# A change to a kernel

A Trainium2 kernel in Tile for eight cores. Each change is traced through the code before it is run; then its result is given, and at the end why.

## The inputs

From the reference program:

~~~python
kernel_name = 'mk_macaron_d1_jaxref_r8_fa618f'
_drawn_inputs = setup_float32
def setup_float32(seed: int=0):
    np.random.seed(seed)
    _w = jnp.asarray
    def _L0_attn_setup():
        import jax, jax.numpy as jnp
        import numpy as np
        EMBED_DIM = 128
        NUM_HEADS = 16
        HEAD_DIM = EMBED_DIM // NUM_HEADS
        KERNEL_SIZE = 64
        B, L = (2, 256)
        key = jax.random.key(0)
        ks = jax.random.split(key, 6)
        x = jax.random.normal(ks[0], (B, L, EMBED_DIM), dtype=jnp.float32)
        qkv_w = jax.random.normal(ks[1], (EMBED_DIM, 3 * EMBED_DIM), dtype=jnp.float32) / np.sqrt(EMBED_DIM)
        qkv_b = jnp.zeros((3 * EMBED_DIM,), dtype=jnp.float32)
        out_w = jax.random.normal(ks[2], (EMBED_DIM, EMBED_DIM), dtype=jnp.float32) / np.sqrt(EMBED_DIM)
        out_b = jnp.zeros((EMBED_DIM,), dtype=jnp.float32)
        proj = jax.random.normal(ks[3], (NUM_HEADS, HEAD_DIM, KERNEL_SIZE), dtype=jnp.float32) / np.sqrt(HEAD_DIM)
        return {'x': x, 'qkv_w': qkv_w, 'qkv_b': qkv_b, 'out_w': out_w, 'out_b': out_b, 'proj': proj}
    _L0_attn_in = _L0_attn_setup()
    def _L0_ffn_setup():
        import jax, jax.numpy as jnp
        import numpy as np
        B, S, D, F, E = (8, 128, 128, 512, 8)
        EPS = 1e-05
        key = jax.random.key(0)
        ks = jax.random.split(key, 4)
        s = 0.02
        return {'input_features': jax.random.normal(ks[0], (B, S, D), jnp.float32), 'centroids': jax.random.normal(ks[1], (E, D), jnp.float32) * 0.1, 'ln_g': jnp.ones((E, D), jnp.float32), 'ln_b': jnp.zeros((E, D), jnp.float32), 'w1': jax.random.normal(ks[2], (E, D, F), jnp.float32) * s, 'b1': jnp.zeros((E, F), jnp.float32), 'w2': jax.random.normal(ks[3], (E, F, D), jnp.float32) * s, 'b2': jnp.zeros((E, D), jnp.float32)}
    _L0_ffn_in = _L0_ffn_setup()
    _d = {'L0_attn_x': _L0_attn_in['x'], 'L0_attn_qkv_w': _L0_attn_in['qkv_w'], 'L0_attn_qkv_b': _L0_attn_in['qkv_b'], 'L0_attn_out_w': _L0_attn_in['out_w'], 'L0_attn_out_b': _L0_attn_in['out_b'], 'L0_attn_proj': _L0_attn_in['proj'], 'L0_ffn_centroids': _L0_ffn_in['centroids'], 'L0_ffn_ln_g': _L0_ffn_in['ln_g'], 'L0_ffn_ln_b': _L0_ffn_in['ln_b'], 'L0_ffn_w1': _L0_ffn_in['w1'], 'L0_ffn_b1': _L0_ffn_in['b1'], 'L0_ffn_w2': _L0_ffn_in['w2'], 'L0_ffn_b2': _L0_ffn_in['b2']}
    _x0 = _d['L0_attn_x']
    _d['L0_attn_x'] = jax.random.normal(jax.random.fold_in(jax.random.key(0), 1), (2, 1024, 128), dtype=_x0.dtype)
    del _x0
    return _d
def setup_float32(seed=0):
    import zlib
    import numpy as np
    out = dict(_drawn_inputs(seed))
    spreads = {'L0_attn_qkv_b': (0.0, 0.1),
     'L0_attn_out_b': (0.0, 0.1),
     'L0_ffn_ln_g': (1.0, 0.6),
     'L0_ffn_ln_b': (0.0, 2.0),
     'L0_ffn_b1': (0.0, 0.558),
     'L0_ffn_b2': (0.0, 0.1)}
    factors = {}
    for name, (base, spread) in spreads.items():
        noise = np.random.default_rng([zlib.crc32(name.encode()), seed]).standard_normal(out[name].shape)
        drawn = base * np.exp(spread * noise) if base else spread * noise
        out[name] = jnp.asarray(drawn.astype(out[name].dtype))
    for name, factor in factors.items():
        out[name] = (out[name] * factor).astype(out[name].dtype)
    return out
def setup_inputs():
    return {k: jnp.asarray(v).astype(jnp.bfloat16) for k, v in setup_float32(0).items()}
~~~

## The kernel

This version passes the check below.

~~~python
from concourse import mybir
import concourse.bass as bass
BF = mybir.dt.bfloat16
F32 = mybir.dt.float32
A = mybir.AluOpType
AF = mybir.ActivationFunctionType
ET = mybir.EngineType
EPS = 1e-5
def input_shard_spec():
    return {"L0_attn_x": (None, ("core_a", "core_b", "hbm"), None)}
def kernel(tc, ins, outs):
    nc = tc.nc
    v, act, pe, pool, sp = nc.vector, nc.scalar, nc.tensor, nc.gpsimd, nc.sync
    out = outs[0]
    X = ins["L0_attn_x"]
    with (
        tc.sbuf_pool(name="c", bufs=1) as cp,
        tc.sbuf_pool(name="w", bufs=1) as wp,
        tc.sbuf_pool(name="h", bufs=4) as hp,
        tc.sbuf_pool(name="h2", bufs=6) as h2p,
        tc.sbuf_pool(name="s", bufs=2) as wk,
        tc.psum_pool(name="big", bufs=4) as pb,
        tc.psum_pool(name="acc", bufs=2) as pa,
        tc.psum_pool(name="tp", bufs=2) as pt,
        tc.manual_schedule(engines={ET.PE, ET.DVE, ET.Activation, ET.Pool}),
    ):
        def big():
            return pb.tile([128, 512], F32, name="big", tag="big")
        def warm(n):
            ps = big()
            for _ in range(n):
                pe.matmul(ps[:, 0:128], wz[:], wz[:], start=True, stop=True)
        x0 = wp.tile([128, 2, 128], BF, name="x0")
        sp.dma_start(out=x0[:], in_=X[:, :, :].rearrange("t p f -> p t f"))
        sm = wp.tile([24, 128], BF, name="sm")
        act.dma_start(out=sm[0:8, :], in_=ins["L0_ffn_ln_g"][:, :])
        act.dma_start(out=sm[16:24, :], in_=ins["L0_ffn_centroids"][:, :])
        sp.dma_start(out=sm[8:16, :], in_=ins["L0_ffn_ln_b"][:, :])
        b1r = wp.tile([8, 512], BF, name="b1r")
        sp.dma_start(out=b1r[:], in_=ins["L0_ffn_b1"][:, :])
        w1 = wp.tile([128, 8, 512], BF, name="w1")
        w2 = wp.tile([128, 8, 4, 128], BF, name="w2")
        qkvw = wp.tile([128, 384], BF, name="qkvw")
        def ldw(lo, hi):
            sp.dma_start(out=w1[:, lo:hi, :], in_=ins["L0_ffn_w1"][lo:hi, :, :].rearrange("e d f -> d e f"))
            sp.dma_start(out=w2[:, lo:hi, :, :], in_=ins["L0_ffn_w2"][lo:hi, :, :].rearrange("e (p c) d -> p e c d", c=4))
        ldw(0, 1)
        ldw(1, 2)
        sp.dma_start(out=qkvw[:], in_=ins["L0_attn_qkv_w"][:, :])
        ldw(2, 4)
        b2 = wp.tile([8, 128], BF, name="b2")
        sp.dma_start(out=b2[:], in_=ins["L0_ffn_b2"][:, :])
        proj = wp.tile([128, 64], BF, name="proj")
        sp.dma_start(out=proj[:], in_=ins["L0_attn_proj"][:, :, :].rearrange("h d m -> (h d) m"))
        ldw(4, 6)
        ldw(6, 8)
        qkvb = wp.tile([128, 384], BF, name="qkvb")
        sp.dma_start(out=qkvb[:], in_=ins["L0_attn_qkv_b"][:].rearrange("(o p) -> o p", o=1).to_broadcast([128, 384]))
        b1l = wp.tile([128, 4096], BF, name="b1l")
        sp.dma_start(out=b1l[:], in_=ins["L0_ffn_b1"][:, :].rearrange("(o e) f -> o (e f)", o=1).to_broadcast([128, 4096]))
        outw = wp.tile([128, 128], BF, name="outw")
        sp.dma_start(out=outw[:], in_=ins["L0_attn_out_w"][:, :])
        obr = wp.tile([128, 128], BF, name="obr")
        sp.dma_start(out=obr[:], in_=ins["L0_attn_out_b"][:].rearrange("(o p) -> o p", o=1).to_broadcast([128, 128]))
        act.preload_act_table_set("natural_log_exp_and_others")
        wz = cp.tile([128, 128], BF, name="wz")
        v.memset(wz[:], 0.0)
        ident = cp.tile([128, 128], BF, name="ident")
        v.memset(ident[:], 0.0)
        pool.affine_select(out=ident[:], in_=ident[:], compare_op=A.not_equal, fill=1.0, base=0,
                           pattern=[[-1, 128]], channel_multiplier=1)
        epst = cp.tile([128, 2], F32, name="epst")
        v.memset(epst[:, 0:1], EPS * EPS)
        v.memset(epst[:, 1:2], EPS)
        hm = cp.tile([128, 4, 4], BF, name="hm")
        v.memset(hm[:], 1.0)
        inv128 = cp.tile([128, 128], BF, name="inv128")
        v.memset(inv128[:], 1.0 / 16384)
        ones = cp.tile([128, 128], BF, name="ones")
        v.memset(ones[:], 1.0 / 128)
        zrow = cp.tile([128, 144], BF, name="zrow")
        v.memset(zrow[:], 0.0)
        pool.affine_select(out=hm[:], in_=hm[:], compare_op=A.is_ge, fill=0.0, base=0,
                           pattern=[[-32, 4], [-8, 4]], channel_multiplier=1)
        pool.affine_select(out=hm[:], in_=hm[:], compare_op=A.is_ge, fill=0.0, base=7,
                           pattern=[[32, 4], [8, 4]], channel_multiplier=-1)
        hm4 = wp.tile([128, 4], F32, name="hm4")
        v.tensor_reduce(hm4[:], hm[:].rearrange("p g j -> p j g"), mybir.AxisListType.X, A.add)
        smT = wp.tile([128, 24], F32, name="smT")
        smC = wp.tile([128, 8], BF, name="smC")
        Ch = wp.tile([128, 8], BF, name="Ch")
        Cl = wp.tile([128, 8], BF, name="Cl")
        b1f = wp.tile([128, 4, 8], F32, name="b1f")
        W1s = wp.tile([128, 8, 512], BF, name="W1s")
        cen = cp.tile([128, 128], BF, name="cen")
        Me = wp.tile([128, 8, 128], BF, name="Me")
        every = [wp.tile([128, 8, 144], BF, name=f"every{t}") for t in range(2)]
        alls = [wp.tile([128, 8, 128], BF, name=f"alls{t}") for t in range(2)]
        def wcols(w, e, c):
            return w[:, e, :].rearrange("p (j c) -> p c j", c=4)[:, c, :]
        class Ffn:
            def __init__(s, x, xo, plus1):
                s.x, s.xo, s.plus1 = x, xo, plus1
                w = lambda n, sh, dt=F32: wk.tile(sh, dt, name=n)
                s.st, s.mv = w("st", [128, 2, 6]), w("mv", [128, 2, 2])
                s.rr, s.vv = w("rr", [128, 2, 2]), w("vv", [128, 2])
                s.zb = w("zb", [128, 2, 128], BF)
                s.zT = [w(f"zT{t}", [128, 128], BF) for t in range(2)] if plus1 else w("zT", [128, 256], BF)
                s.nr, s.hr, s.hb = w("nr", [128, 2]), w("hr", [128, 2]), w("hb", [128, 2])
                s.base = w("base", [128, 2, 128])
                s.mx, s.al, s.ha = w("mx", [128, 2, 8]), w("al", [128, 2]), w("ha", [128, 2])
                s.sc, s.scb = w("sc", [128, 2, 8]), w("scb", [128, 2, 8], BF)
                s.ohT = w("ohT", [8, 2, 128], BF)
                s.cur = [s.base[:, t, :] for t in range(2)]
            def bn(s, t):
                v.bn_stats(s.st[:, t, :], s.x[:, t, :])
            def ag(s, t):
                v.bn_aggr(s.mv[:, t, :], s.st[:, t, :])
            def rstd(s, ts, k):
                r = s.rr[:, k, ts]
                act.activation(r, s.mv[:, ts, 1], AF.Ln, scale=1.0 + EPS if k == 0 else 1.0, bias=epst[:, k:k + 1])
                act.activation(r, r, AF.Exp, scale=-0.5)
            def z(s, t):
                v.tensor_scalar(s.zb[:, t, :], s.x[:, t, :], s.mv[:, t, 0:1], s.rr[:, 0, t:t + 1], A.subtract, A.mult)
            def zt(s, t):
                p = pt.tile([128, 128], BF, name="pz", tag="tp")
                pe.transpose(p[:], s.zb[:, t, :], ident[:])
                return p
            def pre(s, ts):
                v.tensor_scalar(s.vv[:, ts], s.mv[:, ts, 1], 1.0 + EPS, EPS * EPS, A.mult, A.add)
                v.tensor_scalar(s.hr[:, ts], s.rr[:, 1, ts], 0.5, 1.0, A.mult, A.add)
                v.scalar_tensor_tensor(s.hb[:, ts], s.mv[:, ts, 0], 0.5, s.rr[:, 1, ts], A.mult, A.mult)
                v.scalar_tensor_tensor(s.nr[:, ts], s.vv[:, ts], -1.0, s.rr[:, 0, ts], A.mult, A.mult)
                v.tensor_tensor(s.nr[:, ts], s.nr[:, ts], s.rr[:, 1, ts], A.mult)
            def mkbase(s, t):
                pool.tensor_scalar(s.base[:, t, :], s.x[:, t, :], s.hr[:, t:t + 1], s.hb[:, t:t + 1], A.mult, A.subtract)
            def aff(s, p, zt):
                pe.matmul(p, zt, Ch[:], start=True, stop=False)
                pe.matmul(p, zt, Cl[:], start=False, stop=True)
            def mxa(s, p, t):
                v.max(s.mx[:, t, :], p)
            def bias_a(s, ts):
                p = pt.tile([8, 2, 128], BF, name="poh", tag="tp")
                for t in range(ts.start, ts.stop):
                    pe.transpose(p[:, t, :], s.scb[:, t, :], ident[:])
                v.tensor_copy(s.ohT[:, ts, :], p[:, ts, :])
            def bias_b(s, ts):
                p = pt.tile([128, 2, 128], F32, name="pb2", tag="tp")
                for t in range(ts.start, ts.stop):
                    pe.matmul(p[:, t, :], s.ohT[:, t, :], b2[:], start=True, stop=True)
                for t in range(ts.start, ts.stop):
                    o = wk.tile([128, 128], F32, name="run", tag=f"run{t}")[:]
                    v.tensor_tensor(o, p[:, t, :], s.cur[t], A.add)
                    s.cur[t] = o
            def alpha(s, t):
                act.activation(s.al[:, t:t + 1], s.mx[:, t, 0:1], AF.Exp, scale=s.nr[:, t:t + 1])
            def sel1(s, ts):
                v.tensor_scalar(s.ha[:, ts], s.al[:, ts], 2.0, 2.0, A.mult, A.add)
                v.reciprocal(s.ha[:, ts], s.ha[:, ts])
            def sel2(s, p, t):
                v.tensor_scalar(s.sc[:, t, :], p, s.mx[:, t, 0:1], s.ha[:, t:t + 1], A.is_equal, A.mult)
            def select(s, ps, t, e):
                if e == 7:
                    o = s.xo[:, t, :]
                else:
                    o = wk.tile([128, 128], F32, name="run", tag=f"run{t}")[:]
                v.scalar_tensor_tensor(o, ps, s.sc[:, t, e:e + 1], s.cur[t], A.mult, A.add)
                s.cur[t] = o
        x2 = wp.tile([128, 2, 128], F32, name="x2")
        f1 = Ffn(x0, x2, False)
        B2 = slice(0, 2)
        for t in range(2):
            f1.bn(t)
        for t in range(2):
            f1.ag(t)
        f1.rstd(B2, 0)
        f1.rstd(B2, 1)
        v.tensor_scalar(cen[:], ident[:], 1.0, -1.0 / 128, A.mult, A.add)
        warm(27)
        psm = big()[:].bitcast(BF)[:, 0:24]
        pe.transpose(psm, sm[:], ident[0:24, 0:24])
        v.tensor_copy(smC[:], psm[:, 16:24])
        v.tensor_copy(smT[:], psm)
        warm(2)
        pcc = pa.tile([128, 8], F32, name="pcc", tag="acc")
        pe.matmul(pcc[:], cen[:], smC[:], start=True, stop=True)
        f1.z(0)
        f1.z(1)
        v.tensor_copy(Ch[:], pcc[:])
        v.tensor_tensor(Cl[:], pcc[:], Ch[:], A.subtract)
        warm(3)
        pzs = [f1.zt(t) for t in range(2)]
        pz2 = big()[:].bitcast(BF)
        for t in range(2):
            pe.transpose(pz2[:, 128 * t:128 * t + 128], f1.zb[:, t, :], ident[:])
        pb1 = big()[:].bitcast(BF)
        for c in range(4):
            pe.transpose(pb1[:, 8 * c:8 * c + 8], b1r[:].rearrange("e (j c) -> e c j", c=4)[:, c, :], ident[0:8, 0:8])
        xe = [wk.tile([128, 256], BF, name=f"xe{e}", tag=f"xe{e}") for e in range(8)]
        act.activation(xe[0][:], pz2[:, 0:256], AF.Identity, scale=smT[:, 0:1], bias=smT[:, 8:9])
        for t in range(2):
            v.tensor_copy(f1.zT[:, 128 * t:128 * t + 128], pzs[t][:])
        for e in range(2, 8):
            pool.tensor_scalar(xe[e][:], f1.zT[:], smT[:, e:e + 1], smT[:, 8 + e:9 + e], A.mult, A.add)
        v.tensor_copy(b1f[:].rearrange("p c e -> p (c e)"), pb1[:, 0:32])
        paff = pt.tile([128, 2, 8], F32, name="paff", tag="tp")
        for t in range(2):
            f1.aff(paff[:, t, :], f1.zT[:, 128 * t:128 * t + 128])
        f1.pre(B2)
        for t in range(2):
            f1.mkbase(t)
        for t in range(2):
            f1.mxa(paff[:, t, :], t)
        v.tensor_scalar(xe[1][:], f1.zT[:], smT[:, 1:2], smT[:, 9:10], A.mult, A.add)
        warm(4)
        hh = {}
        def up1(e, dve):
            h = hh[e] = hp.tile([128, 4, 256], BF, name="h")
            for k in range(2):
                ps = big()
                for cc in range(2):
                    pe.matmul(ps[:, cc * 256:(cc + 1) * 256], wcols(w1, e, 2 * k + cc), xe[e][:], start=True, stop=True)
                for cc in range(2):
                    c = 2 * k + cc
                    if c in dve:
                        v.tensor_scalar(h[:, c, :], ps[:, cc * 256:(cc + 1) * 256], b1f[:, c, e:e + 1], 0.0, A.add, A.max)
                    else:
                        act.activation(h[:, c, :], ps[:, cc * 256:(cc + 1) * 256], AF.Relu, bias=b1f[:, c, e:e + 1])
        def down1(e):
            ps = pt.tile([128, 2, 128], F32, name="accl", tag="tp") if e == 7 else pa.tile([128, 2, 128], F32, name="acc", tag="acc")
            for t in range(2):
                for c in range(4):
                    pe.matmul(ps[:, t, :], hh[e][:, c, t * 128:(t + 1) * 128], w2[:, e, c, :], start=(c == 0), stop=(c == 3))
            for t in range(2):
                f1.select(ps[:, t, :], t, e)
        DV = {0: (2,), 1: (0, 2), 2: (2,), 3: (2,), 4: (2,), 5: (2,), 6: (2,), 7: (2,)}
        for e in range(10):
            if e < 8:
                up1(e, DV[e])
            if e == 0:
                for t in range(2):
                    f1.alpha(t)
            if e == 1:
                f1.sel1(B2)
                for t in range(2):
                    f1.sel2(paff[:, t, :], t)
                v.tensor_copy(f1.scb[:], f1.sc[:])
            if e == 3:
                f1.bias_a(B2)
            if e == 4:
                f1.bias_b(B2)
            if e == 5:
                pw = pt.tile([128, 2, 128], F32, name="pw", tag="tp")
                for k in range(2):
                    sl = slice(128 * k, 128 * k + 128)
                    pe.matmul(pw[:, k, :], qkvw[:, sl], cen[:], start=True, stop=False)
                    pe.matmul(pw[:, k, :], qkvb[:, sl], inv128[:], start=False, stop=True)
                wT = wp.tile([128, 2, 128], BF, name="wT")
            if e >= 2:
                down1(e - 2)
        act.copy(wT[:], pw[:])
        tri = cp.tile([128, 128], BF, name="tri")
        pool.memset(tri[:], 1.0)
        pool.affine_select(out=tri[:], in_=tri[:], compare_op=A.is_ge, fill=0.0, base=0,
                           pattern=[[1, 128]], channel_multiplier=-1)
        bmask = cp.tile([128, 8, 2, 9], BF, name="bmask")
        pool.memset(bmask[:], 0.0)
        pool.memset(bmask[0:64, :, 0, :], 1.0)
        pool.memset(bmask[64:128, :, 1, :], 1.0)
        va = [cp.tile([128, 16, 9], BF, name=f"va{t}") for t in range(2)]
        for t in range(2):
            pool.memset(va[t][:], 1.0)
        tbl = cp.tile([128, 8, 8], F32, name="tbl")
        pool.memset(tbl[:], 0.0)
        for j in range(1, 8):
            pool.memset(tbl[:, j, 0:j], 1.0)
        wsel = cp.tile([128, 8], F32, name="wsel")
        pid = pool.partition_id()
        pool.tensor_copy(wsel[:], tbl[:].rearrange("p a b -> p (a b)")[:, bass.ds(pid * 8, 8)])
        cb = wp.tile([128, 8], F32, name="cb")
        pool.tensor_tensor(cb[:], smT[:, 8:16], smT[:, 0:8], A.subtract)
        g128 = wp.tile([128, 8], F32, name="g128")
        pool.tensor_scalar(g128[:], smT[:, 0:8], 128.0, None, A.mult)
        bd = wp.tile([128, 4, 64], BF, name="bd")
        pool.tensor_tensor(bd[:], proj[:].unsqueeze(1).to_broadcast([128, 4, 64]),
                           hm4[:].unsqueeze(2).to_broadcast([128, 4, 64]), A.mult)
        for e in range(8):
            pool.tensor_scalar(Me[:, e, :], ident[:], g128[:, e:e + 1], cb[:, e:e + 1], A.mult, A.add)
        wI = cp.tile([128, 8, 128], BF, name="wI")
        pool.tensor_tensor(wI[:], ident[:].unsqueeze(1).to_broadcast([128, 8, 128]),
                           wsel[:].unsqueeze(2).to_broadcast([128, 8, 128]), A.mult)
        fold_ps = {}
        def fold_mm(e, fill=0):
            ps = fold_ps[e] = big()
            for _ in range(fill):
                pe.matmul(ps[:, 0:128], wz[:], wz[:], start=True, stop=True)
            pe.matmul(ps[:], Me[:, e, :], w1[:, e, :], start=True, stop=False)
            pe.matmul(ps[:], ones[:], b1l[:, e * 512:(e + 1) * 512], start=False, stop=True)
        def fold_ev(e, on_act=True):
            (act.copy if on_act else v.tensor_copy)(W1s[:, e, :], fold_ps[e][:])
        wqk = wp.tile([128, 2, 1024], BF, name="wqk")
        wv = wp.tile([128, 128], BF, name="wv")
        wqk_ps = [big() for _ in range(4)]
        for k in range(2):
            for g in range(4):
                pe.matmul(wqk_ps[g][:, 256 * k:256 * k + 256], wT[32 * g:32 * g + 32, k, :],
                          bd[32 * g:32 * g + 32, :, :].rearrange("p h m -> p (h m)"), start=True, stop=True)
        pv = pt.tile([128, 128], F32, name="pv", tag="tp")
        pe.matmul(pv[:], cen[:], qkvw[:, 256:384], start=True, stop=False)
        pe.matmul(pv[:], inv128[:], qkvb[:, 256:384], start=False, stop=True)
        def wqk_ev(g, copy=act.copy):
            copy(wqk[:, :, 256 * g:256 * g + 256], wqk_ps[g][:].rearrange("p (k m) -> p k m", k=2))
        wqk_ev(0)
        wqk_ev(1)
        st = wk.tile([128, 2, 6], F32, name="ast")
        mv = wk.tile([128, 2, 2], F32, name="amv")
        rr = wk.tile([128, 2], F32, name="arr")
        zb = wk.tile([128, 2, 128], BF, name="azb")
        for t in range(2):
            v.bn_stats(st[:, t, :], x2[:, t, :])
        for t in range(2):
            v.bn_aggr(mv[:, t, :], st[:, t, :])
        act.activation(rr[:], mv[:, :, 1], AF.Ln, bias=epst[:, 1:2])
        act.activation(rr[:], rr[:], AF.Exp, scale=-0.5)
        wqk_ev(2)
        wqk_ev(3, v.tensor_copy)
        act.copy(wv[:], pv[:])
        warm(10)
        fold_mm(0)
        fold_ev(0)
        zT = [wk.tile([128, 128], BF, name=f"azT{t}") for t in range(2)]
        pzs = []
        for t in range(2):
            v.tensor_scalar(zb[:, t, :], x2[:, t, :], mv[:, t, 0:1], rr[:, t:t + 1], A.subtract, A.mult)
            p = pt.tile([128, 128], BF, name="pz", tag="tp")
            pe.transpose(p[:], zb[:, t, :], ident[:])
            pzs.append(p)
        for t in range(2):
            v.tensor_scalar(zT[t][:], pzs[t][:], 1.0, None, A.add)
        with tc.collective(replica_groups=[list(range(8))],
                           shared_outs=[every[0][:], every[1][:], alls[0][:], alls[1][:]], sems=4) as cc:
            def bcast(i, dst, src):
                inc = cc.remote_dma_broadcast_einops(dst[:], src, remote_sem=cc.sems[i], repeat="R p f -> S p R f")
                cc.wait_inc(cc.sems[i], inc, acquire=[dst[:]])
            kf = [wp.tile([128, 1024], BF, name=f"kf{t}") for t in range(2)]
            fT = [[wp.tile([128, 8, 128], BF, name=f"f{k}T{t}") for k in range(2)] for t in range(2)]
            send = [wp.tile([128, 144], BF, name=f"send{t}") for t in range(2)]
            bm = bmask[:].rearrange("p a b c -> p (a b c)")
            def relu(on_act, o, i):
                if on_act:
                    act.activation(o, i, AF.Relu)
                else:
                    v.tensor_scalar(o, i, 0.0, None, A.max)
            def values(t):
                p = pt.tile([128, 128], F32, name="pvv", tag="tp")
                pe.matmul(p[:], zT[t][:], wv[:], start=True, stop=True)
                v.tensor_copy(va[t][:, :, 0:8], p[:].rearrange("p (h d) -> p h d", d=8))
            def kfeat(t, j, on_act):
                ps = big()
                pe.matmul(ps[:], zT[t][:], wqk[:, 1, 512 * j:512 * j + 512], start=True, stop=True)
                relu(on_act, kf[t][:, 512 * j:512 * j + 512], ps[:])
            def qk(t, k, g, on_act):
                ps = big()
                for c in range(4):
                    p = 4 * g + c
                    pe.matmul(ps[:, c * 128:c * 128 + 128], wqk[:, k, p * 128:p * 128 + 128], zT[t][:], start=True, stop=True)
                relu(on_act, fT[t][k][:, 4 * g:4 * g + 4, :].rearrange("p a b -> p (a b)"), ps[:])
            def state(t):
                ps = pt.tile([128, 144], F32, name="psS", tag="tp")
                for p in range(8):
                    pe.matmul(ps[:, 18 * p:18 * p + 18], kf[t][:, 128 * p:128 * p + 128],
                              va[t][:, 2 * p:2 * p + 2, :].rearrange("p h d -> p (h d)"), start=True, stop=True)
                v.tensor_tensor(send[t][:], ps[:], bm, A.mult)
                bcast(t, every[t], send[t][:])
            po = {}
            def zero(t):
                po[t] = pa.tile([128, 16, 9], F32, name="po", tag="acc")
                pe.matmul(po[t][:].rearrange("p b c -> p (b c)"), zrow[:, 0:128], zrow[:], start=True, stop=False, skip_group_check=True)
            Ps = {}
            def scores(t, g):
                pss = [big(), big()]
                for k in range(4):
                    p = 4 * g + k
                    for hh_ in range(2):
                        sl = slice(64 * hh_, 64 * hh_ + 64)
                        pe.matmul(pss[hh_][:, 128 * k:128 * k + 128], fT[t][1][sl, p, :], fT[t][0][sl, p, :], start=True, stop=True)
                for hh_ in range(2):
                    ps = pss[hh_]
                    P = Ps[t, g, hh_] = wp.tile([128, 4, 128], BF, name=f"P{t}{g}{hh_}")
                    if hh_ == 0:
                        act.copy(P[:].rearrange("p a b -> p (a b)"), ps[:])
                        pool.affine_select(out=P[:], in_=P[:], compare_op=A.is_ge, fill=0.0, base=0,
                                           pattern=[[0, 4], [1, 128]], channel_multiplier=-1)
                    else:
                        v.tensor_tensor(P[:], ps[:].rearrange("p (a b) -> p a b", a=4),
                                        tri[:].unsqueeze(1).to_broadcast([128, 4, 128]), A.mult)
            def apply(t, g, hh_):
                P = Ps[t, g, hh_]
                for k in range(4):
                    h = 2 * (4 * g + k) + hh_
                    pe.matmul(po[t][:, h, :], P[:, k, :], va[t][:, h, :], start=False, stop=False, skip_group_check=True)
            pre = [wp.tile([128, 144], BF, name=f"pre{t}") for t in range(2)]
            def prefix(t, on_act):
                pp = pt.tile([128, 144], F32, name="pp", tag="tp")
                for r in range(8):
                    pe.matmul(pp[:], wI[:, r, :], every[t][:, r, :], start=(r == 0), stop=(r == 7))
                if on_act:
                    act.copy(pre[t][:], pp[:])
                else:
                    v.tensor_copy(pre[t][:], pp[:])
            rec = wk.tile([128, 2, 16], F32, name="rec")
            ctx = wk.tile([128, 2, 16, 8], BF, name="ctx")
            def inter_mm(t):
                for p in range(8):
                    pe.matmul(po[t][:, 2 * p:2 * p + 2, :].rearrange("p h d -> p (h d)"), fT[t][0][:, p, :],
                              pre[t][:, 18 * p:18 * p + 18], start=False, stop=True, skip_group_check=True)
            def normalise(t):
                v.tensor_scalar(rec[:, t, :], po[t][:, :, 8], 1e-6, None, A.add)
                v.reciprocal(rec[:, t, :], rec[:, t, :])
                v.tensor_tensor(ctx[:, t, :, :], po[t][:, :, 0:8], rec[:, t, :].unsqueeze(2).to_broadcast([128, 16, 8]), A.mult)
            x3 = wp.tile([128, 2, 128], F32, name="x3")
            cT = [wk.tile([128, 128], BF, name=f"cT{t}") for t in range(2)]
            def project_a(t):
                pc = pt.tile([128, 128], BF, name="pc", tag="tp")
                pe.transpose(pc[:], ctx[:, t, :, :].rearrange("p h d -> p (h d)"), ident[:])
                act.copy(cT[t][:], pc[:])
            def project_b(t):
                pj = pt.tile([128, 128], F32, name="pj", tag="tp")
                pe.matmul(pj[:], ones[:], obr[:], start=True, stop=False)
                pe.matmul(pj[:], cT[t][:], outw[:], start=False, stop=True)
                v.tensor_tensor(x3[:, t, :], pj[:], x2[:, t, :], A.add)
            x4 = wp.tile([128, 2, 128], BF, name="x4")
            f2 = Ffn(x3, x4, True)
            hs = {}
            def up2(t, e, on_act):
                ps = big()
                for c in range(4):
                    pe.matmul(ps[:, 128 * c:128 * c + 128], wcols(W1s, e, c), f2.zT[t][:], start=True, stop=True)
                hs[t, e] = h2p.tile([128, 4, 128], BF, name="h2")
                o = hs[t, e][:].rearrange("p a b -> p (a b)")
                if on_act:
                    act.activation(o, ps[:], AF.Relu, scale=1.0 / 128)
                else:
                    v.tensor_scalar(o, ps[:], 1.0 / 128, 0.0, A.mult, A.max)
            def down2(t, e):
                ps = pa.tile([128, 128], F32, name="acc", tag="acc")
                for c in range(4):
                    pe.matmul(ps[:], hs[t, e][:, c, :], w2[:, e, c, :], start=(c == 0), stop=(c == 3))
                f2.select(ps[:], t, e)
            pf = {}
            def route_a(t):
                pf[t] = pt.tile([128, 8], F32, name="paff", tag="tp")
                f2.aff(pf[t][:], f2.zT[t][:])
                f2.pre(slice(t, t + 1))
                f2.mkbase(t)
                f2.mxa(pf[t][:], t)
            def route_b(t):
                f2.sel1(slice(t, t + 1))
                f2.sel2(pf[t][:], t)
                v.tensor_copy(f2.scb[:, t, :], f2.sc[:, t, :])
            values(0)
            kfeat(0, 0, True)
            kfeat(0, 1, False)
            qk(0, 0, 0, True)
            qk(0, 1, 0, False)
            qk(0, 0, 1, True)
            qk(0, 1, 1, True)
            state(0)
            zero(0)
            zero(1)
            scores(0, 0)
            scores(0, 1)
            values(1)
            kfeat(1, 0, False)
            kfeat(1, 1, True)
            apply(0, 0, 1)
            qk(1, 0, 0, False)
            qk(1, 1, 0, True)
            apply(0, 1, 1)
            apply(0, 0, 0)
            qk(1, 0, 1, False)
            qk(1, 1, 1, True)
            apply(0, 1, 0)
            state(1)
            prefix(0, True)
            inter_mm(0)
            normalise(0)
            scores(1, 0)
            fold_mm(1)
            project_a(0)
            fold_ev(1)
            project_b(0)
            f2.bn(0)
            f2.ag(0)
            scores(1, 1)
            apply(1, 0, 1)
            apply(1, 0, 0)
            fold_mm(2)
            f2.rstd(slice(0, 1), 0)
            prefix(1, True)
            fold_ev(2)
            apply(1, 1, 1)
            fold_mm(3)
            f2.z(0)
            p0 = f2.zt(0)
            fold_ev(3, False)
            act.activation(f2.zT[0][:], p0[:], AF.Copy, bias=1.0)
            f2.rstd(slice(0, 1), 1)
            apply(1, 1, 0)
            inter_mm(1)
            normalise(1)
            def step(i):
                if i == 0:
                    route_a(0)
                    project_a(1)
                    f2.alpha(0)
                    fold_mm(4)
                    fold_ev(4, False)
                if i == 1:
                    project_b(1)
                    f2.bn(1)
                    f2.ag(1)
                    route_b(0)
                    f2.rstd(slice(1, 2), 0)
                    fold_mm(5)
                    fold_ev(5)
                if i == 2:
                    f2.z(1)
                    fold_mm(6)
                    fold_ev(6, False)
                    f2.rstd(slice(1, 2), 1)
                if i == 3:
                    pf["p1"] = f2.zt(1)
                    act.activation(f2.zT[1][:], pf["p1"][:], AF.Copy, bias=1.0)
                    fold_mm(7)
                    fold_ev(7)
                if i == 4:
                    f2.bias_a(slice(0, 1))
                if i == 5:
                    route_a(1)
                    f2.alpha(1)
                if i == 6:
                    f2.bias_b(slice(0, 1))
                if i == 7:
                    route_b(1)
                if i == 12:
                    f2.bias_a(slice(1, 2))
                if i == 14:
                    f2.bias_b(slice(1, 2))
            LAG = 3
            units = [(t, e) for t in range(2) for e in range(8)]
            odd = {(1, 1), (1, 4)}
            for i in range(16 + LAG):
                if i < 16:
                    up2(*units[i], units[i] not in odd)
                    step(i)
                if i >= LAG:
                    down2(*units[i - LAG])
                if i - LAG == 7:
                    bcast(2, alls[0], x4[:, 0, :])
            bcast(3, alls[1], x4[:, 1, :])
        o = [out[t, :, :].rearrange("(r p) f -> p r f", p=128) for t in range(2)]
        sp.dma_start(out=o[0], in_=alls[0][:])
        sp.dma_start(out=o[1][:, 0:4], in_=alls[1][:, 0:4])
        act.dma_start(out=o[1][:, 4:8], in_=alls[1][:, 4:8])
~~~

## The check

Each version is built for the chip and then run in the instruction-level simulator with its race detector on. The run must end, and the outputs must be finite and agree with the reference within bounds. A version can fail by a data race, a semaphore race, a deadlock, NaN or inf, wrong values, a read of memory that it has not written, or a refusal by the build. The simulator fills memory that was never written with NaN and refuses most reads of bytes that still belong to an earlier tile. Tile gives a tile its slot at its first write; tiles of one tag take their slots in the order in which the code first writes them, while other ready work may be reordered; a deadlock over slots is found when the kernel is built.

## Change 1, to the kernel above

~~~diff
--- before.py
+++ after.py
@@ -359,12 +359,16 @@
                 ps = big()
                 pe.matmul(ps[:], zT[t][:], wqk[:, 1, 512 * j:512 * j + 512], start=True, stop=True)
                 relu(on_act, kf[t][:, 512 * j:512 * j + 512], ps[:])
-            def qk(t, k, g, on_act):
+            def qk_mm(t, k, g):
                 ps = big()
                 for c in range(4):
                     p = 4 * g + c
                     pe.matmul(ps[:, c * 128:c * 128 + 128], wqk[:, k, p * 128:p * 128 + 128], zT[t][:], start=True, stop=True)
+                return ps
+            def qk_ev(t, k, g, ps, on_act):
                 relu(on_act, fT[t][k][:, 4 * g:4 * g + 4, :].rearrange("p a b -> p (a b)"), ps[:])
+            def qk(t, k, g, on_act):
+                qk_ev(t, k, g, qk_mm(t, k, g), on_act)
             def state(t):
                 ps = pt.tile([128, 144], F32, name="psS", tag="tp")
                 for p in range(8):
@@ -448,24 +452,35 @@
                     pe.matmul(ps[:], hs[t, e][:, c, :], w2[:, e, c, :], start=(c == 0), stop=(c == 3))
                 f2.select(ps[:], t, e)
             pf = {}
+            def route_pre(t):
+                ts = slice(t, t + 1)
+                r0, r1 = f2.rr[:, 0, ts], f2.rr[:, 1, ts]
+                pool.tensor_scalar(f2.vv[:, ts], f2.mv[:, t, 1:2], -1.0 - EPS, -EPS * EPS, A.mult, A.add)
+                pool.tensor_scalar(f2.nr[:, ts], f2.vv[:, ts], r0, r1, A.mult, A.mult)
+                pool.tensor_scalar(f2.hr[:, ts], r1, 0.5, 1.0, A.mult, A.add)
+                pool.tensor_scalar(f2.hb[:, ts], f2.mv[:, t, 0:1], 0.5, r1, A.mult, A.mult)
+                f2.mkbase(t)
+            affs = wk.tile([128, 2, 8], F32, name="affs")
             def route_a(t):
-                pf[t] = pt.tile([128, 8], F32, name="paff", tag="tp")
-                f2.aff(pf[t][:], f2.zT[t][:])
-                f2.pre(slice(t, t + 1))
-                f2.mkbase(t)
-                f2.mxa(pf[t][:], t)
+                p = pt.tile([128, 8], F32, name="paff", tag="tp")
+                f2.aff(p[:], f2.zT[t][:])
+                f2.mxa(p[:], t)
+                v.tensor_scalar(affs[:, t, :], p[:], f2.mx[:, t, 0:1], None, A.is_equal)
             def route_b(t):
-                f2.sel1(slice(t, t + 1))
-                f2.sel2(pf[t][:], t)
-                v.tensor_copy(f2.scb[:, t, :], f2.sc[:, t, :])
+                f2.alpha(t)
+                ts = slice(t, t + 1)
+                pool.tensor_scalar(f2.ha[:, ts], f2.al[:, ts], 2.0, 2.0, A.mult, A.add)
+                pool.tensor_tensor(f2.sc[:, t, :], affs[:, t, :], f2.ha[:, ts].to_broadcast([128, 8]), A.divide)
+                pool.tensor_copy(f2.scb[:, t, :], f2.sc[:, t, :])
             values(0)
             kfeat(0, 0, True)
             kfeat(0, 1, False)
             qk(0, 0, 0, True)
-            qk(0, 1, 0, False)
+            ps = qk_mm(0, 1, 0)
+            state(0)
+            qk_ev(0, 1, 0, ps, False)
             qk(0, 0, 1, True)
             qk(0, 1, 1, True)
-            state(0)
             zero(0)
             zero(1)
             scores(0, 0)
@@ -474,80 +489,81 @@
             kfeat(1, 0, False)
             kfeat(1, 1, True)
             apply(0, 0, 1)
+            prefix(0, True)
             qk(1, 0, 0, False)
             qk(1, 1, 0, True)
             apply(0, 1, 1)
             apply(0, 0, 0)
+            apply(0, 1, 0)
+            inter_mm(0)
+            normalise(0)
             qk(1, 0, 1, False)
             qk(1, 1, 1, True)
-            apply(0, 1, 0)
+            project_a(0)
             state(1)
-            prefix(0, True)
-            inter_mm(0)
-            normalise(0)
-            scores(1, 0)
-            fold_mm(1)
-            project_a(0)
-            fold_ev(1)
             project_b(0)
             f2.bn(0)
             f2.ag(0)
+            scores(1, 0)
+            f2.rstd(slice(0, 1), 0)
+            fold_mm(1)
+            f2.z(0)
             scores(1, 1)
-            apply(1, 0, 1)
-            apply(1, 0, 0)
-            fold_mm(2)
-            f2.rstd(slice(0, 1), 0)
-            prefix(1, True)
-            fold_ev(2)
-            apply(1, 1, 1)
-            fold_mm(3)
-            f2.z(0)
             p0 = f2.zt(0)
-            fold_ev(3, False)
+            fold_ev(1)
             act.activation(f2.zT[0][:], p0[:], AF.Copy, bias=1.0)
             f2.rstd(slice(0, 1), 1)
-            apply(1, 1, 0)
-            inter_mm(1)
-            normalise(1)
+            route_pre(0)
+            route_a(0)
             def step(i):
                 if i == 0:
-                    route_a(0)
+                    route_b(0)
+                    apply(1, 0, 1)
+                    apply(1, 1, 1)
+                    fold_mm(2)
+                    fold_ev(2, False)
+                    apply(1, 0, 0)
+                    apply(1, 1, 0)
+                if i == 1:
+                    prefix(1, True)
+                    fold_mm(3)
+                    fold_ev(3)
+                    inter_mm(1)
+                    normalise(1)
+                if i == 2:
                     project_a(1)
-                    f2.alpha(0)
                     fold_mm(4)
                     fold_ev(4, False)
-                if i == 1:
+                if i == 3:
                     project_b(1)
                     f2.bn(1)
                     f2.ag(1)
-                    route_b(0)
+                    fold_mm(5)
                     f2.rstd(slice(1, 2), 0)
-                    fold_mm(5)
                     fold_ev(5)
-                if i == 2:
+                if i == 4:
                     f2.z(1)
+                    f2.rstd(slice(1, 2), 1)
+                    route_pre(1)
                     fold_mm(6)
                     fold_ev(6, False)
-                    f2.rstd(slice(1, 2), 1)
-                if i == 3:
+                if i == 5:
                     pf["p1"] = f2.zt(1)
                     act.activation(f2.zT[1][:], pf["p1"][:], AF.Copy, bias=1.0)
                     fold_mm(7)
                     fold_ev(7)
-                if i == 4:
+                if i == 6:
+                    route_a(1)
+                    route_b(1)
+                if i == 7:
                     f2.bias_a(slice(0, 1))
-                if i == 5:
-                    route_a(1)
-                    f2.alpha(1)
-                if i == 6:
+                if i == 8:
                     f2.bias_b(slice(0, 1))
-                if i == 7:
-                    route_b(1)
                 if i == 12:
                     f2.bias_a(slice(1, 2))
                 if i == 14:
                     f2.bias_b(slice(1, 2))
-            LAG = 3
+            LAG = 2
             units = [(t, e) for t in range(2) for e in range(8)]
             odd = {(1, 1), (1, 4)}
             for i in range(16 + LAG):
~~~

### Trace

**Step 1. The hunks.**
- `qk` is split into `qk_mm` (one `big` tile, four matmuls) and `qk_ev` (relu into `fT`).
- `route_pre` is new: five Pool ops on `vv`, `nr`, `hr`, `hb`, `base`. `affs` is a new `[128, 2, 8]` F32 tile. `route_a` keeps an equality mask in place of the PSUM tile. `route_b` takes `alpha` and computes `ha`, `sc`, `scb` on Pool, with `A.divide`.
- `state(0)` moves between `qk_mm(0, 1, 0)` and its evacuation.
- `prefix(0)`, `inter_mm(0)`, `normalise(0)` and `project_a(0)` move earlier; the `apply(1, …)` calls, `prefix(1)` and `inter_mm(1)` move into `step(0)` and `step(1)`.
- The `step` table is renumbered, and `LAG` goes from 3 to 2.

**Step 2. Does `state(0)` have its inputs, and can the held `big` tile block it?** It reads `kf[0]`, written by `kfeat(0, 0, True)` and `kfeat(0, 1, False)`, and `va[0]`, written by `values(0)` plus the Pool memset of the ones. All precede it. Its PSUM is a `tp` tile. The `big` writers so far are kfeat, kfeat, qk, qk_mm: four tiles for four slots. The next, `qk(0, 0, 1)`, takes the first kfeat's slot, released by an ACT relu already queued. DVE runs the `send[0]` multiply and then `qk_ev`. That multiply needs only matmuls issued after `qk_mm`, with no need of `qk_ev`. No cycle. `scores(0, 0)` reads `fT[0][1]` after `qk_ev` wrote it.

**Step 3. Does `prefix(0)` now wait on something that waits on it?** It reads `every[0]`, filled by `bcast(0, …)`, whose `cc.wait_inc(cc.sems[i], inc, acquire=[dst[:]])` precedes it in code. Each core sends `send[0]` before its own `prefix(0)`, so the cross-core wait is satisfied without any later instruction. `state(1)` still follows on every core and needs only sends number 0. `cc.sems[0]` to `[3]` are still used once each, in the order 0, 1, 2, 3. The send and the receive buffers of the two broadcasts differ. Which queue carries the wait is inside the library and not printed; in either case the wait needs only sends already made.

**Step 4. Is the accumulation in `po` still whole?** For `po[0]`: `zero(0)` with `start=True`, then `apply(0,0,1)`, `(0,1,1)`, `(0,0,0)`, `(0,1,0)`, then `inter_mm(0)`, then `normalise(0)`. All four applies precede the read. For `po[1]`: `zero(1)`, then in `step(0)` the pairs (0,1), (1,1), (0,0), (1,0), and in `step(1)` `inter_mm(1)` and `normalise(1)`. Could a later start flag clear these bits? The Trainium skill's PSUM page says `first_mm` clears one bank's bits over the written quadrants. `po[0]` and `po[1]` have separate banks, and `prefix` writes a `tp` bank, so the partial sums stand. `inter_mm(0)` reads both halves of `fT[0][0]`, written by the early `qk(0, 0, …)` calls.

**Step 5. The `acc` slots with `LAG = 2`.** The first `down2(0, 0)` is at i=2 and takes `po[0]`'s slot, last read by `normalise(0)` before the loop. At i=3 `down2(0, 1)` takes `po[1]`'s slot, last read by `normalise(1)` at i=1. Both releases precede on PE and DVE. `h2` has six slots and at most three tiles live.

**Step 6. `W1s` by trip.** `up2` runs before `step(i)`. i=0 needs `W1s[0]` (folded long before); i=1 needs `fold_ev(1)`, before the loop; i=2 needs fold 2, in `step(0)`; i=4 needs fold 4, in `step(2)`; i=7 needs fold 7, in `step(5)`. Each is written one trip or more ahead.

**Step 7. Token half 1.** `zT[1]` is written in `step(5)`; `up2(1, 0)` is at i=8. `x3[:, 1]` comes in `step(3)`, `rstd` index 0 there, `z(1)` in `step(4)`, index 1 in `step(4)` before `route_pre(1)`. `sc[:, 1]` is issued in `step(6)`, and `down2(1, 0)` at i=10 uses it. `bias_a` at 12 reads `scb[:, 1]`; `bias_b` at 14 adds into `cur[1]` before `down2(1, 4)`. For half 0, `bias_b` at i=8 precedes `down2(0, 6)`, and `down2(0, 7)` at i=9 writes `x4`, then `bcast(2)`. The bias is in before the last select on both halves.

**Step 8. Is the new arithmetic the same?** Old `nr` is `-(var·(1+EPS) + EPS²)·rr0·rr1`. New `vv` is `var·(-1-EPS) - EPS²`, and `nr` is `vv·r0·r1`: equal. `hr` is `0.5·r1 + 1`, `hb` is `mean·0.5·r1`, as before. `sc` was `equal · 1/(2al+2)`; now it is `affs / (2al+2)`. The mask compares `p` with the maximum of the same F32 values. Equal up to rounding.

**Step 9. Are the Pool operands legal?** GpSimd may not touch PSUM. `route_pre` reads `mv`, `rr` and `x3`; `route_b` reads `al`, `affs` and `ha`: all SBUF. `p` is read only by DVE `max` and `tensor_scalar`, one PSUM input each. Shapes: `f2.rr[:, 0, ts]` is `[128, 1]`, `f2.mv[:, t, 1:2]` is `[128, 1]`, and the broadcast of `[128, 1]` to `[128, 8]` is a zero step on the free dim. Two pointer scalars in one op are both F32. `A.divide` on Pool: the Trainium skill does not say whether it is allowed there, so this remains a residual doubt about the build.

**Step 10. Order between Pool ops.** `vv` to `nr`, and `ha` to `sc` to `scb`, are same-engine read-after-writes. The GPSIMD page warns that consecutive Pool instructions are no barrier between cores, but here each core reads the partitions it wrote itself, and Tile generates the dependencies. ACT's `alpha` needs `nr` (Pool) and `mx` (DVE); Pool's `route_b` then needs `al`. Pool's earlier `route_pre` needs ACT's earlier `rstd` and the `mv` and `x3` that DVE wrote before it. The chain is forward.

**Step 11. `big` and `tp` around the prelude.** `scores(1, 0)` takes two `big` tiles, `fold_mm(1)` one, `scores(1, 1)` two: the fifth reuses a slot freed by the `scores(1, 0)` evacuation, queued on ACT or DVE ahead of `fold_ev(1)`. DVE has `z(0)` between the two scores evacuations; it needs ACT's `rstd`, queued after the `scores(1, 0)` copy. No cycle. The `tp` order is psS, pvv, pp, pc, psS, pj, pz, paff, pp, pc, pj, pz, paff, poh, pb2: each is evacuated before the second following tile needs its slot. `paff` is now released in `route_a` itself.

**Step 12. Forecast.** No ordering, slot or value fault was found. The riskiest new access is the `A.divide` read of `affs` and `ha`. Its inputs are closed by `v.tensor_scalar(affs[:, t, :], p[:], …)` in `route_a` and by the Pool `ha` line just above it; only the engine's support of the operation stays unproved. A pass is expected, with a build refusal as the main alternative.

Verdict before the run: it passes the check (chance of passing: 82 in 100).

### Result

The version was refused by the build.

~~~text
AssertionError: tensor_tensor on nc.gpsimd: divide with in0 dt.float32, in1 dt.float32 and out dt.float32 has no Pool-engine datapath: with a floating-point out the Pool engine runs only pow, or add, subtract and mult on floating-point inputs (neuron-cc: NCC_IBIR766 "the Pool engine only supports pow/add/subtract/mult for float TensorTensor", or NCC_IXCG966 / NCC_IXCG083 when in0 is a 32- or 64-bit integer); use nc.vector.tensor_tensor
~~~

## Trying a fix

Step 9 left `A.divide` on Pool as a doubt, and the message confirms it. In `route_b`, `affs`, `ha` and `sc` are float32, for which Pool's `tensor_tensor` runs only pow, add, subtract and mult. A repair supplies the reciprocal on DVE; the product and the cast stay on Pool.

~~~diff
--- before.py
+++ after.py
@@ -471,5 +471,6 @@
                 ts = slice(t, t + 1)
                 pool.tensor_scalar(f2.ha[:, ts], f2.al[:, ts], 2.0, 2.0, A.mult, A.add)
-                pool.tensor_tensor(f2.sc[:, t, :], affs[:, t, :], f2.ha[:, ts].to_broadcast([128, 8]), A.divide)
+                v.reciprocal(f2.ha[:, ts], f2.ha[:, ts])
+                pool.tensor_tensor(f2.sc[:, t, :], affs[:, t, :], f2.ha[:, ts].to_broadcast([128, 8]), A.mult)
                 pool.tensor_copy(f2.scb[:, t, :], f2.sc[:, t, :])
             values(0)
~~~

DVE already takes reciprocals of float32 in SBUF, and Pool may multiply float32. The product `affs` times `1/(2al+2)` restores the old formula. The new crossing from Pool to DVE and back waits only on `alpha`, whose `nr` and `mx` are produced earlier, so no cycle follows. The refusal came before any simulation, so a hidden ordering fault in the moved stages remains the main risk. Chance of passing: 85 in 100.

The patched version passed the check.

The run confirms that the divide was the only obstacle to a pass; the patched version was not run on a chip. The patch removes the refused instruction. It gives up one part of the change: the reciprocal is back on DVE, so in `step(0)` DVE waits for Pool's `ha` before `fold_ev(2, False)`, and in both calls of `route_b` Pool's product waits for DVE. The message names another place, `nc.vector.tensor_tensor`, which no run tested.

## Why change 1 failed

The deciding rule comes from the build's message: the Pool engine accepts an arithmetic operation only for certain instructions and dtypes, and the instruction is rejected as it is built, before any schedule or value matters.

Before the change nothing asked Pool to divide. `sel1` computed `v.reciprocal(s.ha[:, ts], s.ha[:, ts])`, and `sel2` multiplied, both on DVE.

On a chip. The build refuses this version, so no program exists and nothing reaches a chip.

On a chip. The build refuses this version, so no program exists and nothing reaches a chip.

The trace in hindsight. Step 9 reached the line and left it as "a residual doubt about the build". Step 12 then forecast a pass with the engine's support "unproved". The code showed the warning: `A.divide` appears nowhere else, every other printed Pool arithmetic op uses mult, add or subtract, and the old code took `v.reciprocal` on DVE. That contrast does not prove the refusal, but it made the divide the leading risk.

Step 3 left open which queue carries the wait. In fact `cc.wait_inc` executes nothing by default; this core's later accesses to the `acquire` buffer wait. Its conclusion stands.

Step 11's list of `tp` tiles also omits the first `pvv` and the second `poh` and `pb2`; the refusal does not depend on it.

To carry over. When a change puts arithmetic on Pool, check each ALU operation with its dtypes against what Pool supports for that instruction; a floating-point `tensor_tensor` divide on Pool is refused by the build.
